# A change to a kernel

A Trainium2 kernel in raw Bass. Each change is traced through the code before it is run; then its result is given, and at the end why.

## The inputs

From the reference program:

~~~python
kernel_name = 'mk_lm_tower_d2_tok_ids256_r4_27cbf0'
~~~

The reference program's inputs, by name, type and shape:

~~~text
x: int32 [64, 256]
L0_tok_emb_2: float32 [125000, 64]
L0_tok_emb_3: float32 [125000, 64]
L0_tok_emb_4: float32 [125000, 64]
L0_attn_gamma: float32 [64]
L0_attn_beta: float32 [64]
L0_attn_Wq: float32 [64, 256]
L0_attn_Wk: float32 [64, 256]
L0_attn_Wv: float32 [64, 256]
L0_attn_Wg: float32 [64, 256]
L0_attn_bg: float32 [256]
L0_attn_Wo: float32 [256, 64]
L0_attn_bo: float32 [64]
L0_ffn_ln1_w: float32 [64]
L0_ffn_ln2_w: float32 [64]
L0_ffn_wq: float32 [64, 64]
L0_ffn_wk: float32 [32, 64]
L0_ffn_wv: float32 [32, 64]
L0_ffn_wo: float32 [64, 64]
L0_ffn_router_w: float32 [8, 64]
L0_ffn_w1: float32 [8, 170, 64]
L0_ffn_w2: float32 [8, 64, 170]
L0_ffn_w3: float32 [8, 170, 64]
L1_attn_W_in: float32 [64, 256]
L1_attn_conv_k: float32 [4, 128]
L1_attn_conv_b: float32 [128]
L1_attn_W_x: float32 [128, 144]
L1_attn_W_dt: float32 [16, 128]
L1_attn_b_dt: float32 [128]
L1_attn_A_log: float32 [128, 64]
L1_attn_D_param: float32 [128]
L1_attn_W_out: float32 [128, 64]
L1_ffn_Wr: float32 [64, 64]
L1_ffn_br: float32 [64]
L1_ffn_W1: float32 [64, 64, 128]
L1_ffn_b1: float32 [64, 128]
L1_ffn_W2: float32 [64, 128, 64]
L1_ffn_b2: float32 [64, 64]
~~~

## The kernel

This version passes the check below. Parts that the changes do not touch are left out, as marked.

~~~python
import math
from contextlib import ExitStack
import concourse.bass as bass
from concourse import mybir
F32 = mybir.dt.float32
BF16 = mybir.dt.bfloat16
I32 = mybir.dt.int32
U32 = mybir.dt.uint32
ALU = mybir.AluOpType
ACT = mybir.ActivationFunctionType
AX_X = mybir.AxisListType.X
P = 128
# ... lines 13 to 20 left out
class Kit:
# ... lines 22 to 35 left out
    def block(self, ctx, last=False):
        if not last:
# ... lines 38 to 367 left out
def row_attention_out(nc, kit, wts, H, YT, MIX, h1):
    N, R = TILES // 2, 4
    GROUPS = N // R
    with ExitStack() as c:
# ... lines 372 to 396 left out
        def there(g, n):
            return not isinstance(g, int) or 0 <= g + n < GROUPS
# ... lines 399 to 407 left out
        def _(pool):
            def step(g, b):
                if there(g, 1):
# ... lines 411 to 414 left out
        def _(act):
            def step(g, b):
                if there(g, 1):
# ... lines 418 to 432 left out
        def _(dve):
# ... lines 434 to 439 left out
            def step(g, b):
                if there(g, 0):
                    for i in range(R):
# ... lines 443 to 446 left out
                        if i == 1 and there(g, -1):
# ... lines 448 to 451 left out
        def _(pe):
# ... lines 453 to 483 left out
            def step(g, b):
                for i, what in enumerate(("v0", "g0", "g1", "v1")):
                    if there(g, 0):
                        attend(g, b, i)
                    if there(g, 1):
                        project(g + 1, (b + 1) % 2, i, what)
                    if there(g, 0) and i > 0:
                        out_rows(g, b, i - 1)
                    if i == 0 and there(g, -1):
# ... lines 493 to 544 left out
        def need(eng, name, value):
            if not isinstance(value, int) or value > 0:
                kit.hold(eng, s[name], value)
# ... lines 548 to 1126 left out
def mamba(nc, kit, wts, H, bc_dram):
    CHUNKS, SC = 8, 8
    PIECES = SC // 2
    TC = SC * LEN // P
    CW = SC * LEN
    NS, DI, RANK, TAPS = 64, 128, 16, 4
    GROUP = 4
    with ExitStack() as c:
        sb = lambda n, s, d=F32: kit.sb(c, n, s, d)
        sem = lambda n: kit.sem(c, n)
        ident, w_in, w_x, w_dt, w_out, chan, A, before = (wts.ident, wts.mb_in, wts.mb_x, wts.mb_dt, wts.mb_out, wts.mb_chan, wts.mb_a, wts.mb_before)
# ... lines 1138 to 1142 left out
        slots = sb("slots6", [NS, NS])
        slots_i = sb("slots_i6", [NS, NS], I32)
        index = sb("index6", [NS, 1])
        index_i = sb("index_i6", [NS, 1], I32)
# ... lines 1147 to 1156 left out
        bc = sb("bc6", [2 * NS, 2, 2, LEN])
        last = sb("last6", [2 * NS, 2, SC])
# ... lines 1159 to 1163 left out
        last_c = sb("last_c6", [NS, SC])
        least = sb("least6", [DI, 1])
        cand = sb("cand6", [DI, NS])
        flag = sb("flag6", [NS, 4])
        place = sb("place6", [NS, NS])
        dead = sb("dead6", [NS, DI])
        lastbc = sb("lastbc6", [NS, SC])
        tail = sb("tail6", [DI, SC])
        todo = sb("todo6", [1, NS + 2])
        todo_i = sb("todo_i6", [1, NS + 2], I32)
# ... lines 1174 to 1183 left out
        names = ("consts turned spread weights_ready var_ready rs_ready x_ready xt_done xt_out conv_done u_out gate_done g_out "
                 "bc_done bc_out dt_done z_out ey_ready ey_read lw_ready delta_free y_ready "
# ... lines 1186 to 1194 left out
        def need(eng, name, value):
            if value > 0:
                eng.wait_ge(s[name], value)
        def there(n):
            return 0 <= n < CHUNKS
        STEPS = range(-2, CHUNKS + 1)
        def live_states(eng, ch, body):
            row = todo_i[:]
            eng.wait_ge(s["todo_ready"], ch + 1)
            count = eng.value_load(row[0:1, NS:NS + 1], min_val=0, max_val=NS)
            done = eng.value_load(row[0:1, NS + 1:NS + 2], min_val=0, max_val=NS * CHUNKS)
# ... lines 1206 to 1208 left out
            with eng.If(count > GROUP):
                with eng.Fori(1, NS // GROUP) as mid:
# ... lines 1211 to 1216 left out
        def _(sp):
            for ch in range(CHUNKS):
                def rows(row, k, done):
                    state = sp.value_load(row[0:1, bass.ds(k, 1)], min_val=0, max_val=NS - 1)
                    for j, dst, name in ((0, Bb, "b"), (1, Cb, "c")):
                        kit.hold(sp, s[name + "_free"], done + k + 1)
                        got = bc_dram[j, bass.ds(state, 1), ch * CW:(ch + 1) * CW]
                        sp.dma_start(flat(dst[:]), got.to_broadcast([DI, CW])).then_inc(s[name + "_in"], 16)
                for b in range(2):
                    sp.wait_ge(stored[b], 16 * 2 * (ch + 1))
                live_states(sp, ch, rows)
                sp.sem_inc(s["todo_read"], 1)
        @block.gpsimd
        def _(pool):
            pool.memset(half[:], -0.5)
            pool.iota(slots_i[:], pattern=[[1, NS]], base=0, channel_multiplier=0)
            pool.iota(index_i[:], pattern=[[0, 1]], base=0, channel_multiplier=1).then_inc(s["consts"], 1)
            pool.drain()
            def roots(n):
                pool.wait_ge(s["var_ready"], n + 1)
                pool.tensor_tensor(rs[:], var[:], half[:], ALU.pow).then_inc(s["rs_ready"], 1)
            for n in range(CHUNKS):
                roots(n)
        @block.scalar
        def _(act):
            act.wait_ge(s["consts"], 2)
            act.activation(A[:], A[:], ACT.Exp).then_inc(s["consts"], 1)
            def logs(n):
                for p in range(PIECES):
                    act.wait_ge(s["ey_read"], n * PIECES + p + 1)
                    act.activation(lw[:, two(p)], lw[:, two(p)], ACT.Ln).then_inc(s["lw_ready"], 1)
            def skip_term(n):
                need(act, "yg_ready", n * PIECES)
                need(act, "u_out", (n + 1) * PIECES)
                act.activation(Y[:], u[:, n % 2], ACT.Copy, scale=chan[:, 6:7]).then_inc(s["y_ready"], 1)
            def convolved(n):
                need(act, "yg_ready", (n - 1) * PIECES)
                for p in range(PIECES):
                    act.wait_ge(s["conv_done"], n * PIECES + p + 1)
                    act.activation(u[:, n % 2, two(p)], ps_c[p][:], ACT.Silu, bias=chan[:, 4:5]).then_inc(s["u_out"], 1)
            def gates(n):
                for p in range(PIECES):
                    act.wait_ge(s["gate_done"], n * PIECES + p + 1)
                    need(act, "yg_ready", (n - 1) * PIECES + p + 1)
                    act.activation(Gt[:, two(p)], ps_c[p][:], ACT.Silu).then_inc(s["g_out"], 1)
            def store(n, p):
                act.wait_ge(s["bc_out"], n * PIECES + p + 1)
                at = n * CW + p * 2 * LEN
                act.dma_start(bc_dram.rearrange("j n w -> (j n) w")[:, at:at + 2 * LEN], flat(bc[:, p % 2])).then_inc(stored[p % 2], 16)
            def mixes(n):
                need(act, "flag_ready", n - 1)
                for p in range(PIECES):
                    act.wait_ge(s["bc_done"], n * PIECES + p + 1)
                    use = n * (PIECES // 2) + p // 2
                    if use > 0:
                        act.wait_ge(stored[p % 2], 16 * use)
                    act.activation(last[:, n % 2, two(p)], ps_z[p % 2][:, :, LEN - 1], ACT.Copy)
                    act.activation(bc[:, p % 2], ps_z[p % 2][:], ACT.Copy).then_inc(s["bc_out"], 1)
                    if p > 0:
                        store(n, p - 1)
                store(n, PIECES - 1)
            def powers(ch):
                def one(row, k, done):
                    state = act.value_load(row[0:1, bass.ds(k, 1)], min_val=0, max_val=NS - 1)
                    kit.hold(act, s["e_free"], done + k + 1)
                    act.activation(e[:, :, 1:LEN], delta[:, :, 1:LEN], ACT.Exp, scale=A[:, bass.ds(state, 1)]).then_inc(s["e_ready"], 1)
                    act.wait_ge(s["delta_free"], ch + 1)
                    kit.hold(act, s["w_free"], done + k + 1)
                    act.activation(w[:], S[:], ACT.Sigmoid, scale=A[:, bass.ds(state, 1)], bias=guard[:]).then_inc(s["w_ready"], 1)
                live_states(act, ch, one)
                act.sem_inc(s["todo_read"], 1)
            def tokens(n):
                need(act, "gate_done", (n - 2) * PIECES)
                for q in range(2):
                    act.wait_ge(s["xt_done"], n * 2 + q + 1)
                    act.activation(xt[:, n % 3, q, :, 3:LEN + 3], ps_t[:], ACT.Copy).then_inc(s["xt_out"], 1)
            def sizes(n):
                act.drain()
                for p in range(PIECES):
                    act.wait_ge(s["dt_done"], n * PIECES + p + 1)
                    need(act, "delta_free", n)
                    act.activation(ey[:, two(p)], ps_z[p % 2][:], ACT.Abs, bias=chan[:, 5:6])
                    act.activation(delta[:, two(p)], ps_z[p % 2][:], ACT.Relu, bias=chan[:, 5:6]).then_inc(s["z_out"], 1)
                    act.drain()
                    act.activation(ey[:, two(p)], ey[:, two(p)], ACT.Exp, scale=-1.0)
# ... lines 1302 to 1312 stand in the diff
                    mixes(ch + 1)
                if there(ch):
# ... lines 1315 to 1321 stand in the diff
            dve.sem_inc(s["b_free"], 1)
            dve.sem_inc(s["c_free"], 1)
            dve.sem_inc(s["e_free"], 1)
            dve.sem_inc(s["w_free"], 1)
            dve.memset(xt[:], 0.0)
            dve.memset(S[:], 0.0)
            dve.memset(e[:], 0.0)
            dve.memset(guard[:], -math.log(1e-12))
            dve.memset(todo[:], 0.0)
            dve.memset(keep[:], 1.0).then_inc(s["consts"], 1)
            for tap in range(TAPS):
                dve.tensor_copy(pick[:, tap], ident[0:7, tap:tap + 1].to_broadcast([7, P]))
            dve.wait_ge(s["turned"], 1)
            dve.tensor_copy(wxt[:], ps_f[0:RANK, P:2 * P])
            dve.tensor_copy(chant[:], ps_f[0:7, 0:P]).then_inc(s["weights_ready"], 1)
            dve.wait_ge(s["spread"], 1)
            for tap in range(TAPS):
                dve.tensor_tensor(wtap[:, tap], w_in[:, 0:DI], ps_c[tap][:, 0, 0:DI], ALU.mult)
            dve.tensor_copy(wz[:], ps_f[:, 2 * P:3 * P]).then_inc(s["weights_ready"], 1)
            dve.wait_ge(s["consts"], 3)
            dve.tensor_scalar(A[:], A[:], -1.0, None, ALU.mult)
            dve.tensor_copy(slots[:], slots_i[:])
            dve.tensor_copy(index[:], index_i[:])
            dve.drain()
            def means(n):
                for q in range(2):
                    tiles = slice(8 * q, 8 * q + 8)
                    rows = H[:, n * TC + 8 * q:n * TC + 8 * q + 8, :].rearrange("p (h i) d -> p i h d", h=2)
                    dve.tensor_reduce(st[:, 0, tiles].rearrange("p (i h) -> p i h", h=2), rows, AX_X, ALU.add)
                dve.drain()
                dve.tensor_scalar(st[:, 1], st[:, 0], 1.0 / D, None, ALU.mult)
            def norm(n):
                need(dve, "xt_done", n * 2)
                dve.drain()
                for q in range(2):
                    tiles = slice(8 * q, 8 * q + 8)
                    rows = H[:, n * TC + 8 * q:n * TC + 8 * q + 8, :].rearrange("p (h i) d -> p i h d", h=2)
                    mean = st[:, 1, tiles].rearrange("p (i h) -> p i h", h=2).unsqueeze(3).to_broadcast([P, 4, 2, D])
                    dve.tensor_tensor(x[:, tiles].rearrange("p (i h) d -> p i h d", h=2), rows, mean, ALU.subtract)
                dve.drain()
                dve.tensor_tensor(sq[:], x[:], x[:], ALU.mult)
                dve.drain()
                dve.tensor_reduce(st[:, 2], sq[:], AX_X, ALU.add)
                dve.drain()
                dve.tensor_scalar(var[:], st[:, 2], 1.0 / D, LN_EPS, ALU.mult, ALU.add).then_inc(s["var_ready"], 1)
            def scale(n):
                dve.wait_ge(s["rs_ready"], n + 1)
                dve.tensor_tensor(x[:], x[:], bcast(rs[:], D), ALU.mult).then_inc(s["x_ready"], 1)
            def add(ch):
                for g in range(2):
                    dve.wait_ge(s["o_done"], ch * 2 + g + 1)
                    rows = H[:, ch * TC + g * (TC // 2):ch * TC + (g + 1) * (TC // 2), :]
                    dve.tensor_tensor(rows, rows, ps_z[g][:].rearrange("p a l -> p (a l)").rearrange("p (t d) -> p t d", d=D), ALU.add).then_inc(s["h_out"], 1)
            def sizes(n):
                for p in range(PIECES):
                    dve.wait_ge(s["ey_ready"], n * PIECES + p + 1)
                    dve.scalar_tensor_tensor(ey[:, two(p)], lw[:, two(p)], -1.0, ey[:, two(p)], ALU.add, ALU.subtract).then_inc(s["ey_read"], 1)
                dve.drain()
                for p in range(PIECES):
                    dve.tensor_tensor(delta[:, two(p)], delta[:, two(p)], ey[:, two(p)], ALU.subtract)
                if there(n - 1):
                    add(n - 1)
                dve.drain()
                for p in range(PIECES):
                    dve.wait_ge(s["lw_ready"], n * PIECES + p + 1)
                    dve.tensor_tensor(delta[:, two(p)], delta[:, two(p)], lw[:, two(p)], ALU.add)
                dve.drain()
            def sums(n, pieces):
                for j in range(2 * pieces[0], 2 * pieces[-1] + 2):
                    done = dve.tensor_tensor_scan(S[:, j, LEN - 2::-1], keep[:, 1:LEN], delta[:, j, :0:-1], 0.0, ALU.mult, ALU.add)
                return done
            def alive(n):
                dve.tensor_copy(last_c[:], last[NS:2 * NS, n % 2])
                dve.tensor_reduce(least[:], delta[:, :, LEN - 1], AX_X, ALU.min)
                dve.drain()
                dve.tensor_scalar(cand[:], A[:], least[:], None, ALU.mult).then_inc(s["cand_ready"], 1)
                dve.wait_ge(s["y_ready"], n + 1)
                dve.tensor_tensor(u[:, n % 2], delta[:], u[:, n % 2], ALU.mult)
                dve.wait_ge(s["cand_done"], n + 1)
                dve.tensor_reduce(flag[:, 0:1], ps_f[0:NS, 0:DI], AX_X, ALU.max)
                dve.drain()
                dve.tensor_scalar(flag[:, 2:3], flag[:, 0:1], UNDERFLOW, None, ALU.is_lt)
                dve.drain()
                dve.tensor_scalar(flag[:, 1:2], flag[:, 2:3], -1.0, 1.0, ALU.mult, ALU.add)
                dve.tensor_tensor(lastbc[:], last[0:NS, n % 2], last_c[:], ALU.mult)
                dve.tensor_copy(dead[:], flag[:, 2:3].to_broadcast([NS, DI])).then_inc(s["flag_ready"], 1)
                sums(n, (0, 1))
                dve.wait_ge(s["rank_done"], n + 1)
                dve.tensor_copy(flag[:, 3:4], ps_f[0:NS, 128:129])
                dve.tensor_tensor(tail[:], ps_f[:, 192:192 + SC], u[:, n % 2, :, LEN - 1], ALU.mult)
                dve.drain()
                dve.tensor_scalar(place[:], slots[:], flag[:, 3:4], flag[:, 1:2], ALU.is_equal, ALU.mult).then_inc(s["place_ready"], 1)
                dve.tensor_tensor(Y[:, :, LEN - 1], Y[:, :, LEN - 1], tail[:], ALU.add)
                dve.tensor_tensor(todo[:, NS + 1:NS + 2], todo[:, NS + 1:NS + 2], todo[:, NS:NS + 1], ALU.add)
                if there(n + 2):
                    means(n + 2)
                dve.drain()
                dve.wait_ge(s["list_done"], n + 1)
                dve.tensor_copy(todo[:, 0:NS + 1], ps_f[0:1, 256:256 + NS + 1])
                dve.drain()
                need(dve, "todo_read", 2 * n)
                dve.tensor_copy(todo_i[:], todo[:]).then_inc(s["todo_ready"], 1)
            def accumulate(ch):
                def one(row, k, done):
                    kit.hold(dve, s["b_in"], (done + k + 1) * 16)
                    dve.tensor_tensor(V[:], u[:, ch % 2], Bb[:], ALU.mult).then_inc(s["b_free"], 1)
                    dve.drain()
                    kit.hold(dve, s["e_ready"], done + k + 1)
                    dve.tensor_tensor_scan(flat(V[:]), flat(e[:]), flat(V[:]), 0.0, ALU.mult, ALU.add).then_inc(s["e_free"], 1)
                    dve.drain()
                    kit.hold(dve, s["w_ready"], done + k + 1)
                    dve.tensor_tensor(V[:], V[:], w[:], ALU.mult).then_inc(s["w_free"], 1)
                    dve.drain()
                    kit.hold(dve, s["c_in"], (done + k + 1) * 16)
                    dve.tensor_tensor(V[:], V[:], Cb[:], ALU.mult).then_inc(s["c_free"], 1)
                    dve.drain()
                    dve.tensor_tensor(Y[:], Y[:], V[:], ALU.add)
                    dve.drain()
                live_states(dve, ch, one)
            def gated(ch):
                for p in range(PIECES):
                    dve.wait_ge(s["g_out"], ch * PIECES + p + 1)
                    dve.tensor_tensor(V[:, two(p)], Y[:, two(p)], Gt[:, two(p)], ALU.mult).then_inc(s["yg_ready"], 1)
            for ch in STEPS:
                if there(ch):
                    sizes(ch)
                    alive(ch)
                elif there(ch - 1):
                    add(ch - 1)
                if there(ch + 2):
                    if not there(ch):
                        means(ch + 2)
                    norm(ch + 2)
                if there(ch):
                    sums(ch, (2, 3)).then_inc(s["delta_free"], 1)
                    dve.drain()
                if there(ch + 2):
                    scale(ch + 2)
                if there(ch):
                    accumulate(ch)
                    gated(ch)
        @block.tensor
        def _(pe):
            skip = dict(skip_group_check=True)
            pe.transpose(ps_f[0:7, 0:P], chan[:], ident[:])
            pe.transpose(ps_f[0:RANK, P:2 * P], w_x[:, 0:RANK], ident[:]).then_inc(s["turned"], 1)
            need(pe, "weights_ready", 1)
            pe.matmul(ps_f[:, 2 * P:3 * P], wxt[:], w_dt[:], start=True, stop=True)
            for tap in range(TAPS):
                mm = pe.matmul(ps_c[tap][:, 0, 0:DI], pick[:, tap], chant[:], start=True, stop=True)
            mm.then_inc(s["spread"], 1)
            need(pe, "weights_ready", 2)
            pe.wait_ge(s["consts"], 3)
            side = (slice(0, D), slice(D, P))
            def out(ch):
                for g in range(2):
                    need(pe, "yg_ready", ch * PIECES + 2 * g + 2)
                    need(pe, "z_out", min(ch + 2, CHUNKS) * PIECES - 2 + g + 1)
                    for t in range(8):
                        mm = pe.matmul(ps_z[g][:].rearrange("p a l -> p (a l)")[:, D * t:D * t + D], flat(V[:])[:, P * (8 * g + t):P * (8 * g + t) + P], w_out[:], start=True, stop=True)
                    mm.then_inc(s["o_done"], 1)
            def gates(n):
                for q in range(2):
                    for h in range(2):
                        p = 2 * q + h
                        need(pe, "u_out", min(n + 2, CHUNKS) * PIECES - PIECES + p + 1)
                        pe.matmul(ps_c[p][:], w_in[side[h], DI:2 * DI], xt[side[h], n % 3, q, :, 3:LEN + 3], start=True, stop=True).then_inc(s["gate_done"], 1)
            def mixes(n, pieces):
                for p in pieces:
# ... lines 1491 to 1497 stand in the diff
            def largest(n):
                pe.wait_ge(s["cand_ready"], n + 1)
                pe.transpose(ps_f[0:NS, 0:DI], cand[:], ident[:]).then_inc(s["cand_done"], 1)
            def ranks(n):
                pe.wait_ge(s["flag_ready"], n + 1)
                pe.matmul(ps_f[0:NS, 128:129], before[:], flag[:, 1:2], start=True, stop=True)
                pe.matmul(ps_f[:, 192:192 + SC], dead[:], lastbc[:], start=True, stop=True).then_inc(s["rank_done"], 1)
            def listed(n):
                pe.wait_ge(s["place_ready"], n + 1)
                pe.matmul(ps_f[0:1, 256:256 + NS], index[:], place[:], start=True, stop=True)
# ... lines 1508 to 1515 stand in the diff
            def turn(n):
                pe.wait_ge(s["x_ready"], n + 1)
                for q in range(2):
                    need(pe, "xt_out", n * 2 + q)
                    for i in range(4):
                        both = x[:, 8 * q + 2 * i:8 * q + 2 * i + 2, :].rearrange("p h d -> p (h d)")
                        mm = pe.transpose(ps_t[:].rearrange("p a l -> p (a l)")[:, P * i:P * i + P], both, ident[:])
                    mm.then_inc(s["xt_done"], 1)
            def convolve(n):
                for q in range(2):
                    pe.wait_ge(s["xt_out"], n * 2 + q + 1)
                    for h in range(2):
                        need(pe, "g_out", (n - 2) * PIECES + 2 * q + h + 1)
                        need(pe, "u_out", (n - 1) * PIECES + 2 * q + h + 1)
                    for tap in range(TAPS):
                        for h in range(2):
                            mm = pe.matmul(ps_c[2 * q + h][:], wtap[side[h], tap], xt[side[h], n % 3, q, :, tap:tap + LEN],
                                           start=(tap == 0), stop=(tap == TAPS - 1), **skip)
                            if tap == TAPS - 1:
                                mm.then_inc(s["conv_done"], 1)
            for ch in STEPS:
                if there(ch - 1):
                    out(ch - 1)
# ... lines 1539 to 1544 stand in the diff
                    ranks(ch)
                if there(ch + 1):
                    mixes(ch + 1, (2,))
                if there(ch):
# ... lines 1549 to 1558 stand in the diff
def sparse_experts(nc, kit, a, wts, H, xs, out):
    with ExitStack() as top:
        GATE = kit.sb(top, "GATE", [P, 2, TILES])
        OWNER = kit.sb(top, "OWNER", [1, PAGES], I32)
        ys = nc.dram_tensor("ys_dram", (2 * P, TILES, D), F32).ap()
        route_and_scatter(nc, kit, wts, H, GATE, OWNER, xs)
        run_experts(nc, kit, a, wts, OWNER, xs, ys)
        combine(nc, kit, H, GATE, ys, out)
def route_and_scatter(nc, kit, wts, H, GATE, OWNER, xs):
    NE, T = 64, 8
    STEPS = TILES // T
    NB = 4
    ROUND = 2.0 ** 23
    with ExitStack() as c:
        sb = lambda n, s, d=F32: kit.sb(c, n, s, d)
        sem = lambda n: kit.sem(c, n)
        ident, wr, prior_f = wts.ident, wts.sparse_r, wts.prior
        prior = sb("prior9", [P, P], BF16)
        ones = sb("ones9", [P, P], BF16)
        onesf = sb("onesf9", [P, NE])
        iota_i = sb("iota_i9", [P, T, NE], I32)
        iota = sb("iota9", [P, T, NE])
        place_i = sb("place_i9", [P, 2, TILES], I32)
        place = sb("place9", [P, 2, TILES])
        eps2 = sb("eps2_9", [P, 1])
        cen = sb("cen9", [P, 2, T, D])
        sq = sb("sq9", [P, T, D])
        st = sb("st9", [P, 3, T])
        ss = sb("ss9", [P, 2, T])
        root = sb("root9", [P, 2, T])
        rs = sb("rs9", [P, T])
        rows = sb("rows9", [P, NB, 2, T, ROW])
        slot_now = sb("slot_now9", [P, NB, 2, T], U32)
        slot_f = sb("slot_f9", [P, 2, T])
        xt = sb("xt9", [D + 1, T * P])
        lg = sb("lg9", [P, 2, T, NE])
        top = sb("top9", [P, T, 8])
        topi = sb("topi9", [P, T, 8], U32)
        idx = sb("idx9", [P, 2, T])
        hot = sb("hot9", [P, 2, T, NE])
        both = sb("both9", [P, T, NE], BF16)
        at = sb("at9", [P, T, NE])
        jump = sb("jump9", [P, T, NE])
        mt = sb("mt9", [P, 2, T, NE])
        L1 = sb("L1_9", [P, 2, TILES])
        nxt = sb("nxt9", [P, NE])
        end = sb("end9", [P, NE])
        past = sb("past9", [P, NE])
        over = sb("over9", [P, NE])
        fresh = sb("fresh9", [P, NE])
        upto = sb("upto9", [P, NE])
        first = sb("first9", [P, NE])
        shift = sb("shift9", [P, NE])
        used = sb("used9", [P, 1])
        own = sb("own9", [1, PAGES])
        ps_x = kit.ps(c, "ps_x9", [P, T * P])
        ps_l = kit.ps(c, "ps_l9", [P, 512])
        ps_r = kit.ps(c, "ps_r9", [P, 512])
        ps_n = kit.ps(c, "ps_n9", [P, 512])
        names = ("consts ready ss_ready root_ready x_ready copied xt_done xt_out l_done lg_out both_ready n_done r_done seats_read "
                 "rows_ready all_sent own_in diff_ready exp_done").split()
        s = {n: sem(n + "_9") for n in names}
        s["scattered"] = kit.indirect["scattered"]
        block = kit.block(c)
        @block.sync
        def _(sp):
            sp.wait_ge(s["all_sent"], 1)
            sp.dma_start(own[:], xs.rearrange("(g r) d -> g (r d)", r=P)[:, D + 1:D + 2].rearrange("g o -> o g"), allow_slow_non_contiguous=True).then_inc(s["own_in"], 16)
        @block.gpsimd
        def _(pool):
            pool.iota(iota_i[:], pattern=[[0, T], [1, NE]], base=0, channel_multiplier=0)
            pool.iota(place_i[:], pattern=[[P * TILES, 2], [1, TILES]], base=0, channel_multiplier=TILES).then_inc(s["consts"], 1)
            def scatter(n, q):
                kit.hold(pool, s["rows_ready"], n + 1)
                kit.hold(pool, s["copied"], n + 1)
                for j in range(2):
                    for t in range(T):
                        pool.indirect_dma_start(xs, bass.IndirectOffsetOnAxis(ap=slot_now[:, q, j, t:t + 1], axis=0),
                                                rows[:, q, j, t, :], None).then_inc(s["scattered"][q], 16)
            with pool.Fori(0, STEPS // NB) as i:
# ... lines 1639 to 1828 left out
def run_experts(nc, kit, a, wts, OWNER, xs, ys):
    NE, HID, T, BUF = 64, 128, 4, 4
    GROUPS = PAGES // T
    with ExitStack() as c:
# ... lines 1833 to 1841 left out
        to = sb("to10", [P, BUF, T], U32)
# ... lines 1843 to 1925 left out
        def _(pe):
# ... lines 1927 to 1955 left out
            last = GROUPS // BUF - 1
            for b in range(BUF):
                g = last * BUF + b
                if b + 2 < BUF:
                    turn(last, b + 2)
                if b + 1 < BUF:
                    hidden(g + 1, last, b + 1)
                down(g, b)
def combine(nc, kit, H, GATE, ys, out):
    T = 8
    STEPS = TILES // T
    BUF = 4
    with ExitStack() as c:
# ... lines 1969 to 1975 left out
        block = kit.block(c, last=True)
# ... lines 1977 to 2101 left out
~~~

## The check

Each version is built for the chip and then run in the instruction-level simulator with its race detector on. The run must end, and the outputs must be finite and agree with the reference within bounds. A version can fail by a data race, a semaphore race, a deadlock, NaN or inf, wrong values, a read of memory that it has not written, or a refusal by the build. The simulator fills memory that was never written with NaN and refuses most reads of bytes that still belong to an earlier tile.

## Change 1, to the kernel above

~~~diff
--- before.py
+++ after.py
@@ -1302,11 +1302,15 @@
                     act.drain()
                     act.activation(lw[:, two(p)], ey[:, two(p)], ACT.Identity, bias=1.0).then_inc(s["ey_ready"], 1)
             for ch in STEPS:
-                if there(ch):
+                if ch > 0 and there(ch):
                     logs(ch)
                     skip_term(ch)
                 if there(ch + 1):
                     convolved(ch + 1)
+                if ch + 1 == 0:
+                    sizes(0)
+                    logs(0)
+                    skip_term(0)
                 if there(ch):
                     gates(ch)
                 if there(ch + 1):
@@ -1315,7 +1319,7 @@
                     powers(ch)
                 if there(ch + 2):
                     tokens(ch + 2)
-                if there(ch + 1):
+                if ch + 1 > 0 and there(ch + 1):
                     sizes(ch + 1)
         @block.vector
         def _(dve):
@@ -1491,7 +1495,7 @@
                     pe.wait_ge(s["u_out"], n * PIECES + p + 1)
                     if p < 2:
                         need(pe, "h_out", (n - 2) * 2 + p + 1)
-                        need(pe, "z_out", (n - 1) * PIECES + p + 3)
+                        need(pe, "z_out", max(n - 1, 0) * PIECES + p + 3)
                     else:
                         need(pe, "bc_out", n * PIECES + p - 1)
                     pe.matmul(ps_z[p % 2][:], w_x[:, RANK:RANK + 2 * NS], u[:, n % 2, two(p)], start=True, stop=True).then_inc(s["bc_done"], 1)
@@ -1508,8 +1512,11 @@
                 pe.matmul(ps_f[0:1, 256 + NS:257 + NS], flag[:, 1:2], flag[:, 1:2], start=True, stop=True).then_inc(s["list_done"], 1)
             def sizes(n, pieces):
                 for p in pieces:
+                    if n == 0:
+                        pe.wait_ge(s["u_out"], p + 1)
                     if p < 2:
-                        need(pe, "bc_out", n * PIECES + p + 3)
+                        if n > 0:
+                            pe.wait_ge(s["bc_out"], n * PIECES + p + 3)
                     else:
                         need(pe, "z_out", n * PIECES + p - 1)
                     pe.matmul(ps_z[p % 2][:], wz[:], u[:, n % 2, two(p)], start=True, stop=True).then_inc(s["dt_done"], 1)
@@ -1539,6 +1546,8 @@
                 if there(ch):
                     gates(ch)
                     largest(ch)
+                if ch + 1 == 0:
+                    sizes(0, (0, 1, 2, 3))
                 if there(ch + 1):
                     mixes(ch + 1, (0, 1))
                 if there(ch):
@@ -1549,10 +1558,11 @@
                     listed(ch)
                 if there(ch + 1):
                     mixes(ch + 1, (3,))
+                if ch + 1 > 0 and there(ch + 1):
                     sizes(ch + 1, (0, 1))
                 if there(ch + 2):
                     turn(ch + 2)
-                if there(ch + 1):
+                if ch + 1 > 0 and there(ch + 1):
                     sizes(ch + 1, (2, 3))
                 if there(ch + 2):
                     convolve(ch + 2)
~~~

### Trace

1. The hunks in order.
   - Scalar, top of step: `logs(ch)` and `skip_term(ch)` now run only for `ch > 0`.
   - Scalar, new block at `ch + 1 == 0`: `sizes(0)`, `logs(0)`, `skip_term(0)` after `convolved(0)`. It touches `ps_z`, `ey`, `delta`, `lw`, `Y` and semaphores `z_out`, `ey_ready`, `lw_ready`, `y_ready`.
   - Scalar, end of step: `sizes(ch + 1)` only for `ch + 1 > 0`.
   - Tensor `mixes`: the `z_out` target becomes `max(n - 1, 0) * PIECES + p + 3`.
   - Tensor `sizes`: for `n == 0` a wait on `u_out`, and no `bc_out` wait.
   - Tensor loop at `ch = -1`: `sizes(0, (0, 1, 2, 3))` ahead of `mixes(0, (0, 1))`.
   - Tensor loop, later: both old `sizes` calls only for `ch + 1 > 0`.

2. New order at ch = -1. Tensor runs `sizes(0)` p = 0..3, `mixes(0)` p = 0..3, `turn(1)`, `convolve(1)`, with any unprinted calls not placed. Scalar runs `convolved(0)`, `sizes(0)`, `logs(0)`, `skip_term(0)`, `mixes(0)`, `tokens(1)`. Vector still runs `means(1)`, `norm(1)`, `scale(1)`, then at ch = 0 `sizes(0)` and `alive(0)`. Before the change Scalar ran `mixes(0)` ahead of `sizes(0)`, so chunk 0 has had its two `ps_z` users swapped.

3. Does the new prologue deadlock? Tensor `sizes(0)` p = 0, 1 wait for `u_out` 1 and 2, given by `convolved(0)`. p = 2, 3 wait for `z_out` 1 and 2, given by Scalar `sizes(0)` p = 0, 1. Scalar `logs(0)` waits for `ey_read` 1..4 from Vector `sizes(0)`. Vector reaches that after `norm(1)`, which needs `xt_done` 2 (from `turn(0)` at ch = -2), and after `scale(1)`, which needs `rs_ready` 2 from Pool. Neither needs anything behind `logs(0)` on Scalar. Tensor `turn(1)` q = 1 needs `xt_out` 3 from `tokens(1)`, which follows `mixes(0)` on Scalar, and that needs, beside the completion of its own stores (`stored`), only `bc_done` from Tensor instructions already passed. No cycle appears.

4. Are the `ps_z` banks guarded in the swapped order? `mixes(0)` p = 0 waits `z_out` 0 + 0 + 3 = 3, meaning `sizes(0)` p = 2 has been read out of `ps_z[0]`. p = 1 waits 4 for `ps_z[1]`. p = 2, 3 wait `bc_out` 1 and 2. These are the right counts.

5. What of `mixes(1)`, whose `z_out` targets are still 3 and 4 while the banks' last user is now `mixes(0)` p = 2, 3? It also waits `u_out` 1 * 4 + 0 + 1 = 5, raised by `convolved(1)`, which stands behind Scalar's `mixes(0)` reads. The Trainium skill gives ScalarE as a strict FIFO, and `z_out` already rests on this style, since it is attached only to the second of two readers of `ps_z`. `sizes(1)` p = 0, 1 then wait `bc_out` 7 and 8. No bank fault is claimed here.

6. Which orderings rode on the old sequence? Vector's `alive(0)` begins `dve.tensor_copy(last_c[:], last[NS:2 * NS, n % 2])`. The writer of `last[:, 0]` is Scalar's `mixes(0)`: `act.activation(last[:, n % 2, two(p)], ps_z[p % 2][:, :, LEN - 1], ACT.Copy)`. Does Vector wait for it?
   - Vector's waits before that copy are `ey_ready` 1..4 and `lw_ready` 1..4 in `sizes(0)`.
   - In the old order `ey_ready` came from Scalar `sizes(0)`, behind `mixes(0)`, so it covered `last`.
   - Now `ey_ready` comes from `sizes(0)` and `lw_ready` from `logs(0)`, both ahead of `mixes(0)`.
   - Vector has no wait on `bc_out` or `bc_done` in `alive`. The only wait tying the two the other way, `need(act, "flag_ready", n - 1)`, is -1 for n = 0 and is not emitted.

   The Vector read of `last[64:128, 0, :]` and the Scalar write of it therefore have nothing between them.

7. Timing on that pair: after `lw_ready` 4, Vector has one remaining piece of `delta`, a drain, and then the copy. Scalar has `skip_term(0)` over a whole chunk per partition before its first write of `last`. With 16 tiles in TC, SC * LEN is 2048, so that activation is around 2 µs by the Trainium skill's rate. The read most probably comes first and finds bytes `mixes` has not yet written. The second read, `dve.tensor_tensor(lastbc[:], last[0:NS, n % 2], last_c[:], ALU.mult)`, follows `y_ready` 1 and `cand_done` 1. `cand_done` comes from Tensor `largest(0)` after `gates(0)`, whose `u_out` 5 does imply Scalar `mixes(0)`, so this read is covered while the first is not.

8. Is `u` safe too? `alive(0)` does `dve.tensor_tensor(u[:, n % 2], delta[:], u[:, n % 2], ALU.mult)` after `y_ready` 1. Tensor's `mixes(0)` reads the same `u[:, 0, two(p)]` as moving operand. Formerly `dt_done` of `sizes(0)`, issued after `mixes(0)` on Tensor, preceded `ey_ready`. Now `y_ready` 1 follows `skip_term(0)` and implies only `dt_done`. Tensor `mixes(0)` p = 2 must wait for `bc_out` 1, which Scalar gives after `skip_term(0)`, that is after `y_ready` 1. So Vector may overwrite `u` while p = 2 and p = 3 are still to read it. This is a second unordered pair, and it would also feed `bc` with scaled tokens.

9. Remaining places. `delta` and `ey` for chunk 0 keep the handshakes `ey_ready`, `ey_read` and `lw_ready`. `Y` has no earlier reader for chunk 0. From n = 1 on, Scalar `mixes(n)` precedes `sizes(n)` again, so `ey_ready` covers `last`, and Tensor `mixes` precedes `sizes`. The faults are confined to chunk 0. No new operand is of a new kind.

10. Weighing. The `last` pair and the `u` pair lack any ordering on every schedule. The `last` read comes first in program order and would probably also see unwritten bytes, so NaN or an unwritten read are alternative labels. The missing order is the root, and the race detector should name it. The forecast is a data race on `last`, with `u` close behind.

Verdict before the run: it fails with a data race (chance of passing: 4 in 100).

### Result

The version read memory that it had not written, or went out of bounds.

~~~text
RuntimeError: Attempt to read data for sbuf tensor last6 (id: 143) accessed memory that's potentially conflicting with
  - gate5 (line 29, 
~~~

## Trying a fix

Step 6 found it. `last6` (id 143) is read before its first write, so its bytes still belong to `gate5`; "line 29," is where that entry is cut. A `bc_out` wait heading `alive` orders this read and also mends step 8's overwrite of `u`.

~~~diff
--- before.py
+++ after.py
@@ -1396,4 +1396,5 @@
                 return done
             def alive(n):
+                dve.wait_ge(s["bc_out"], (n + 1) * PIECES)
                 dve.tensor_copy(last_c[:], last[NS:2 * NS, n % 2])
                 dve.tensor_reduce(least[:], delta[:, :, LEN - 1], AX_X, ALU.min)
~~~

`bc_out` 4 follows every Scalar write of `last[:, 0]` and, through `bc_done`, every Tensor `mixes(0)` read of `u[:, 0]`. Scalar reaches it with `ey_read` 4, which Vector gives in `sizes(0)` before the wait, so no cycle forms. Later counts are already implied by `ey_ready`, and later increments follow the counted ones on Scalar. The remaining risk is the swapped `ps_z` use, where `mixes(1)` relies on `u_out` 5, or something in left-out lines. Chance of passing: 88 in 100.

The patched version passed the check.

The run confirms that one `bc_out` wait removes the refused read and that nothing else fails the check; the patched version was not run on a chip. The message shows that some bytes of the read were still unwritten. It does not show that the read came before the first write of `last6`, as the text above the patch says. It does not show the `u` overwrite apart. The patch cures both orderings. At chunk 0 it also holds `least` and `cand` behind Scalar's `mixes(0)`, an overlap given up. A copy moved lower, with the wait just above it and ahead of the `u` multiply, would keep it.

## Why change 1 failed

The deciding rule is the checker's: it refuses most reads of bytes that the tile's own writer has not yet written and that are still marked as an earlier tile's. In the passing kernel Scalar ran `mixes(0)` before `sizes(0)`, so `ey_ready` covered the writes of `last`.

A chip could be harmed: nothing in the failing code orders the pair, so stale bytes can enter `lastbc` and the matmul with `dead`. Not run on a chip.

The trace in hindsight. Step 10 went wrong, and the timing in step 7 was incomplete. `logs(0)` needs only `ey_read`, so `lw_ready` 4 can be up while Vector is still in its subtractions, with all four 512-element adds to come and not one piece. The read was thus shown to be unordered with the four writes, but not to precede the first of them. Step 7 had concluded that the read "most probably comes first and finds bytes `mixes` has not yet written", yet step 10 took the missing order as the verdict and said "the race detector should name it". It assumed, unchecked, that a race is reported before an unwritten read. The check states that most reads of an earlier tile's bytes are refused, and chunk 0 is the first use of `last[:, 0]`.

The counts recheck: `mixes(0)` waits `z_out` 3 and 4, and `gates(0)` waits `u_out` 5 to 8.

Step 8's second fault, the overwrite of `u[:, 0]` while Tensor's `mixes(0)` may still have to read it, stands in the failing code. Step 8 named only p = 2, 3, but p = 0, 1 are unordered too: Tensor issues them after all of `sizes(0)`, and neither `dt_done` 4 nor `y_ready` 1 implies that they have run. No message reports it. The patched version does not have it: `bc_out` 4 follows `bc_done` 4, so those reads are over.

To carry over. When a producer is moved behind the semaphore that used to cover it, check each consumer's waits for every chunk whose order changed. If the unguarded read may meet bytes that their writer has not yet written, count the refusal of the read (where an earlier tile held the bytes) as a likely report beside a data race.
